# A change to a kernel

A Trainium2 kernel in Tile. Each change is traced through the code before it is run; then its result is given, and at the end why.

## The inputs

From the reference program:

~~~python
kernel_name = 'mk_decoder_preln_d1_seqx_r2_07b9dd'
~~~

The reference program's inputs, by name, type and shape:

~~~text
x: float32 [2, 2048, 512]
ctx_1024: float32 [2, 154, 512]
L0_attn_w_qkv: float32 [512, 1536]
L0_attn_proj_matrix: float32 [16, 32, 128]
L0_attn_w_out: float32 [512, 512]
L0_attn_b_out: float32 [512]
L0_xattn_Wq: float32 [512, 512]
L0_xattn_bq: float32 [512]
L0_xattn_Wk: float32 [512, 512]
L0_xattn_bk: float32 [512]
L0_xattn_Wv: float32 [512, 512]
L0_xattn_bv: float32 [512]
L0_xattn_Wo: float32 [512, 512]
L0_xattn_bo: float32 [512]
L0_ffn_router_w: float32 [512, 8]
L0_ffn_w_gate: float32 [8, 512, 256]
L0_ffn_w_up: float32 [8, 512, 256]
L0_ffn_w_down: float32 [8, 256, 512]
L0_ffn_ws_gate: float32 [512, 512]
L0_ffn_ws_up: float32 [512, 512]
L0_ffn_ws_down: float32 [512, 512]
~~~

## The kernel

This version passes the check below. Parts that the changes do not touch are left out, as marked.

~~~python
import math
from contextlib import ExitStack
import concourse.bass as bass
import concourse.tile as tile
from concourse import mybir
from concourse.masks import make_identity
from concourse._compat import with_exitstack
F32 = mybir.dt.float32
FR = mybir.dt.float32r
AF = mybir.ActivationFunctionType
ALU = mybir.AluOpType
AX = mybir.AxisListType
PSUM = bass.MemoryType.PSUM
DRAM = bass.MemoryType.DRAM
P = 128
D = 512
NC = D // P
H = 16
HD = 32
FEAT = 128
TB = 512
NT = TB // P
E = 8
TOPK = 6
F = 256
NF = F // P
LN_EPS = 1e-5
Z_EPS = 1e-8
LAG = 3
SC = 4
GROUP = 2
# ... lines 32 to 58 left out
):
    nc = tc.nc
    tokens = x.shape[0]
    nblk = tokens // TB
    bpb = nblk // batches
    keys = ctx_t.shape[1] // batches
    const = ctx.enter_context(tc.tile_pool(name="const", bufs=1))
    big = ctx.enter_context(tc.tile_pool(name="big", bufs=17))
    work = ctx.enter_context(tc.tile_pool(name="work", bufs=4))
    small = ctx.enter_context(tc.tile_pool(name="small", bufs=4))
    ps = ctx.enter_context(tc.tile_pool(name="ps", bufs=8 - SC, space=PSUM))
    sc = ctx.enter_context(tc.tile_pool(name="sc", bufs=SC, space=PSUM))
    dram = ctx.enter_context(tc.tile_pool(name="dram", bufs=1, space=DRAM))
    summed_up = ctx.enter_context(ExitStack())
    rows = ctx.enter_context(ExitStack())
    rowp = rows.enter_context(tc.tile_pool(name="rowp", bufs=1, side="right"))
    kvp = summed_up.enter_context(tc.tile_pool(name="kvp", bufs=4, side="right"))
    attending = ctx.enter_context(ExitStack())
    early = attending.enter_context(tc.tile_pool(name="early", bufs=5))
    ident = const.tile([P, P], F32, name="ident")
    make_identity(nc, ident)
    power = const.tile([P, 1], F32, name="power")
    nc.gpsimd.memset(power, -0.5)
    ones = const.tile([P, HD], F32, name="ones")
    nc.gpsimd.memset(ones, 1.0)
    def chunked(w):
        return w.rearrange("(c p) n -> p c n", p=P)
    def bank(name):
        return ps.tile([P, 512], F32, tag="ps", name=name)
    def eight(shape, dtype, name):
        return big.tile(shape, dtype, tag="b8", name=name)
    def half(name, dtype=F32):
        return work.tile([P, 512], dtype, tag="kp", name=name, bufs=9)
    def pair_of(name, n=TB):
        return work.tile([P, 2, n], FR, tag="hl", name=name, bufs=4)
    def tile_of(d, b, t):
        at = b * TB + t * P
        return d[at : at + P, :]
    def load_row(d, name):
        row = rowp.tile([P, D], F32, tag="row", name=name)
        nc.sync.dma_start(out=row, in_=d.to_broadcast([P, D]))
        return row
    def low(dst, src, hi, eng=None):
        (eng or nc.vector).tensor_tensor(dst, src, hi.bitcast(F32), ALU.subtract)
    def load_weight(w, name):
        raw = eight([P, NC, w.shape[1]], F32, f"raw_{name}")
        for k in range(NC):
            nc.sync.dma_start(out=raw[:, k], in_=w[k * P : (k + 1) * P, :])
        return [raw[:, k] for k in range(NC)]
    def split_weight(raw, name, busy=False):
        hi = eight([P, NC, D], FR, f"{name}_hi")
        lo = eight([P, NC, D], FR, f"{name}_lo")
        for k in range(NC):
            if isinstance(raw, list):
                part = raw[k]
            else:
                part = load_tile(raw, 0, k, name)
            if busy:
                nc.gpsimd.tensor_scalar(hi[:, k], part, 1.0, None, ALU.mult)
            else:
                nc.scalar.copy(hi[:, k], part)
            low(lo[:, k], part, hi[:, k], nc.gpsimd if busy or k % 2 else nc.vector)
        return hi, lo
    TERMS = ((0, 0), (1, 0), (0, 1))
    def product(dst, pairs):
        todo = [(a[i], b[j]) for a, b in pairs for i, j in TERMS]
        for n, (a, b) in enumerate(todo):
            nc.tensor.matmul(dst, lhsT=a, rhs=b, start=n == 0, stop=n == len(todo) - 1)
            yield
    def project(dst, w, col, src):
        return product(
            dst,
            [
                (
                    (w[0][:, k, col : col + P], w[1][:, k, col : col + P]),
                    (src[0][:, k, :], src[1][:, k, :]),
                )
                for k in range(NC)
            ],
        )
    def times(dst, src, t, w):
        rows = slice(t * P, (t + 1) * P)
        return product(
            dst,
            [
                ((src[0][:, k, rows], src[1][:, k, rows]), (w[0][:, k, :], w[1][:, k, :]))
                for k in range(w[0].shape[1])
            ],
        )
    class Dense:
        def __init__(self):
            self.waiting = []
            self.timed = []
        def add(self, *parts):
            self.waiting += parts
        def after(self, n, do):
            self.timed.append([n, do])
        def tick(self):
            for timer in self.timed:
                timer[0] -= 1
            due = [t for t in self.timed if t[0] <= 0]
            self.timed = [t for t in self.timed if t[0] > 0]
            for _, do in due:
                do()
        def fill(self, n=None):
            while (self.waiting or self.timed) and (n is None or n > 0):
                if self.waiting:
                    try:
                        next(self.waiting[0])
                    except StopIteration:
                        self.waiting.pop(0)
                        continue
                self.tick()
                n = n and n - 1
        def run(self):
            while self.waiting:
                self.fill(1)
        def until(self, made, key):
            while key not in made:
                self.fill(1)
    dense = Dense()
    class Columns:
        first = True
        def batch(self):
            self.first = True
        def matmul(self, *args, **kw):
            ins = nc.tensor.matmul(*args, **kw)
            tc.keep_in_program_order(ins)
    columns = Columns()
    def fl(k, f):
        return int((k + 1) * f + 1e-6) - int(k * f + 1e-6)
    def normalize(xs, name, xn=None, pinned=False):
        xn = xs if xn is None else xn
        st = small.tile([P, 6], F32, tag="st", name=f"st_{name}")
        mv = small.tile([P, 2], F32, tag="mv", name=f"mv_{name}")
        sd = small.tile([P, 1], F32, tag="sd", name=f"sd_{name}")
        rs = small.tile([P, 1], F32, tag="rs", name=f"rs_{name}")
        stats = nc.vector.bn_stats(st, xs)
        if pinned:
            tc.keep_in_program_order(stats)
        nc.vector.bn_aggr(mv, st)
        with tc.high_priority():
            nc.gpsimd.tensor_scalar(sd, mv[:, 1:2], LN_EPS, None, ALU.add)
            nc.gpsimd.tensor_tensor(rs, sd, power, ALU.pow)
        nc.vector.tensor_scalar(xn, xs, mv[:, 0:1], rs, ALU.subtract, ALU.mult)
        return xn
    def transposed(xn, xt, t, name):
        pt = ps.tile([P, NC, P], F32, tag="ps", name=f"pt_{name}")
        for c in range(NC):
            nc.tensor.transpose(pt[:, c, :], xn[:, c * P : (c + 1) * P], ident)
        rows = slice(t * P, (t + 1) * P)
        nc.scalar.copy(xt[0][:, :, rows], pt)
        low(xt[1][:, :, rows], pt, xt[0][:, :, rows])
    def layernorm(d, b, at, xts, name):
        made = {}
        def values(t):
            if t == 0:
                xts[b] = new_xt(f"{name}{b}")
            made[t] = normalize(load_tile(d, at, t, f"{name}{b}_"), f"{name}{b}_{t}")
            yield from ()
        def turn(t):
            transposed(made.pop(t), xts[b], t, f"{name}{b}_{t}")
            yield
            yield
        return [values(t) for t in range(NT)], [turn(t) for t in range(NT)]
    def new_xt(name):
        return [eight([P, NC, TB], FR, f"{n}_{name}") for n in ("xh", "xl")]
    def load_tile(d, b, t, name):
        xs = work.tile([P, D], F32, tag="xs", name=f"xs{name}{b}_{t}", bufs=5)
        nc.sync.dma_start(out=xs, in_=tile_of(d, b, t))
        return xs
    def stack(dst, d, parts=(0, 1, 0)):
        for r, part in enumerate(parts):
            nc.sync.dma_start(
                out=dst[r * HD : (r + 1) * HD].bitcast(F32),
                in_=d[part].rearrange("(h d) n -> d h n", d=HD),
            )
    def store_pair(d, hl):
        nc.sync.dma_start(out=d.rearrange("r p n -> p r n"), in_=hl.bitcast(F32))
    def out_tile(name, src, dst, row, parts, w):
        xs = work.tile([P, D], F32, tag="xs", name=f"xr_{name}", bufs=5)
        nc.sync.dma_start(out=xs, in_=src)
        nc.gpsimd.tensor_tensor(xs, xs, row, ALU.add)
        po = bank(f"po_{name}")
        yield from product(po, [(part, (w[0][:, c, :], w[1][:, c, :])) for c, part in enumerate(parts)])
        nc.vector.tensor_tensor(xs, xs, po, ALU.add)
        dense.after(8, lambda: nc.sync.dma_start(out=dst, in_=xs))
    x1 = [dram.tile([TB, D], F32, name=f"x1_{b}") for b in range(nblk)]
    x2 = [dram.tile([TB, D], F32, name=f"x2_{b}") for b in range(nblk)]
    xts = {0: new_xt("a0")}
    xs = [half(f"xs{t}") for t in range(NT)]
    for t in range(NT):
        nc.sync.dma_start(out=xs[t], in_=tile_of(x, 0, t))
    wk = load_weight(w_qkv[:, D : 2 * D], "wk")
    for t in range(NT):
        normalize(xs[t], f"a0_{t}")
    wv = load_weight(w_qkv[:, 2 * D :], "wv")
    raw = wk
    wk = [eight([P, NC, D], FR, f"wk_{i}") for i in ("hi", "lo")]
    for t in range(NT):
        pt = ps.tile([P, NC, P], F32, tag="ps", name=f"pt_a0_{t}")
        for c in range(NC):
            nc.tensor.transpose(pt[:, c, :], xs[t][:, c * P : (c + 1) * P], ident)
        hi, lo = (h[:, :, t * P : (t + 1) * P] for h in xts[0])
        a = nc.scalar.copy(hi, pt)
        b = nc.vector.tensor_tensor(lo, pt, hi.bitcast(F32), ALU.subtract)
        c = nc.scalar.copy(wk[0][:, t], raw[t])
        d = (nc.gpsimd if t % 2 else nc.vector).tensor_tensor(wk[1][:, t], raw[t], wk[0][:, t].bitcast(F32), ALU.subtract)
    praw = eight([3 * HD, H * FEAT], F32, "praw")
    for r in range(3):
        nc.sync.dma_start(out=praw[r * HD : (r + 1) * HD], in_=proj)
    wv = split_weight(wv, "wv")
    pst = eight([3 * HD, H * FEAT], FR, "pst")
    nc.vector.tensor_copy(pst, praw)
    rest = slice(2 * HD, 3 * HD)
    low(pst[rest], praw[rest], pst[rest])
    wq = split_weight(load_weight(w_qkv[:, :D], "wq"), "wq")
    kvs, kszs, pkvs, kaccs, made_kv = [], [], [], [], []
    qd = [[dram.tile([2, P, TB], F32, name=f"qd{b}_{c}") for c in range(NC)] for b in range(nblk)]
    stks, vas, kps = {}, {}, {}
    def to_heads(hl, d, src):
        nc.scalar.copy(hl[:, 0], src)
        low(hl[:, 1], src, hl[:, 0])
        store_pair(d, hl)
    def features(src, name, e=None):
        e = half(f"e_{name}") if e is None else e
        nc.scalar.activation(e, src, AF.Relu, scale=-1.0)
        nc.scalar.activation(e, e, AF.Exp, scale=-1.0)
        nc.vector.scalar_tensor_tensor(e, src, 0.0, e, ALU.max, ALU.add)
        return e
    def key_chunk(b, c):
        pk = bank(f"pk{b}_{c}")
        yield from project(pk, wk, c * P, xts[b])
        kd = dram.tile([2, P, TB], F32, tag=f"kd{c}", name=f"kd{b}_{c}", bufs=2)
        to_heads(pair_of(f"khl{b}_{c}"), kd, pk)
        def read():
            stks[b, c] = eight([3 * HD, 4, TB], FR, f"kst{b}_{c}")
            stack(stks[b, c], kd)
        dense.after(8, read)
    def value_tile(b, t):
        if t == 0:
            vas[b] = eight([P, NT, D], F32, f"va{b}")
        pv = bank(f"pv{b}_{t}")
        yield from times(pv, xts[b], t, wv)
        nc.scalar.copy(vas[b][:, t], pv)
    def query_chunk(b, c):
        pq = bank(f"pq{b}_{c}")
        yield from project(pq, wq, c * P, xts[b])
        to_heads(pair_of(f"qhl{b}_{c}"), qd[b][c], pq)
    def key_features(b, c, t):
        if (b % bpb, c, t) == (0, 0, 0):
            bt = b // bpb
            kaccs.append(eight([P, H * FEAT], F32, f"kacc{bt}"))
            nc.gpsimd.memset(kaccs[bt], 0.0)
        rows = slice(t * P, (t + 1) * P)
        pp = sc.tile([P, 4, FEAT], F32, tag="sc", name=f"pp{b}_{c}_{t}")
        for h in range(4):
            head = slice((4 * c + h) * FEAT, (4 * c + h + 1) * FEAT)
            nc.tensor.matmul(
                pp[:, h], lhsT=stks[b, c][:, h, rows], rhs=pst[:, head], start=True, stop=True
            )
        kp = features(pp.rearrange("p h f -> p (h f)"), f"k{b}_{c}_{t}")
        acc = kaccs[b // bpb][:, c * 512 : (c + 1) * 512]
        nc.gpsimd.tensor_tensor(acc, acc, kp, ALU.add)
        kps[b, c, t] = kp
    def key_values(b, c, t):
        bt = b // bpb
        if len(pkvs) == bt:
            pkvs.append(ps.tile([P, NC, FEAT], F32, tag="ps", name=f"pkv{bt}"))
            made_kv.append(0)
        kp = kps.pop((b, c, t))
        for h in range(4):
            col = (4 * c + h) * HD
            columns.matmul(
                pkvs[bt][h * HD : (h + 1) * HD, c, :],
                lhsT=vas[b][:, t, col : col + HD],
                rhs=kp[:, h * FEAT : (h + 1) * FEAT],
                start=made_kv[bt] == 0,
                stop=b % bpb == bpb - 1 and t == NT - 1,
                skip_group_check=True,
            )
        made_kv[bt] += 1
        if made_kv[bt] == bpb * NC * NT:
            summary(bt)
    def summary(bt):
        kvt = work.tile([P, NC, FEAT], F32, tag="kp", name=f"kvt{bt}", bufs=9)
        nc.vector.tensor_copy(kvt, pkvs[bt])
        pt = ps.tile([P, NC, P], F32, tag="ps", name=f"ptkv{bt}")
        for c in range(NC):
            nc.tensor.transpose(pt[:, c, :], kvt[:, c, :], ident)
        kvs.append(kvp.tile([P, H, HD], F32, tag="kv", name=f"kv{bt}"))
        nc.vector.tensor_copy(
            kvs[bt].rearrange("p h d -> p (h d)"), pt.rearrange("p c n -> p (c n)")
        )
        ksz = kvp.tile([P, NC, 4, HD], F32, tag="kv", name=f"ksz{bt}")
        nc.gpsimd.memset(ksz, 0.0)
        kszs.append(ksz)
        pks = bank(f"pks{bt}")
        for c in range(NC):
            nc.tensor.matmul(
                pks[c * HD : (c + 1) * HD, :],
                lhsT=ones,
                rhs=kaccs[bt][:, c * 512 : (c + 1) * 512],
                start=True,
                stop=True,
            )
        ks = half(f"ks{bt}")
        nc.vector.tensor_copy(ks, pks)
        dense.fill(0)
        pt = ps.tile([P, 4, P], F32, tag="ps", name=f"ptks{bt}")
        for h in range(4):
            nc.tensor.transpose(pt[:, h, :], ks[:, h * FEAT : (h + 1) * FEAT], ident)
        for c in range(NC):
            nc.vector.tensor_copy(ksz[:, c, :, c : c + 1], pt[:, :, c * HD : c * HD + 1])
    for b in range(nblk):
        ln, tr = layernorm(x, b + 1, b + 1, xts, "a") if b + 1 < nblk else ([], [])
        dense.add(key_chunk(b, 0), value_tile(b, 0), value_tile(b, 1), key_chunk(b, 1))
        dense.add(value_tile(b, 2), *ln[:1], value_tile(b, 3), *ln[1:2], key_chunk(b, 2), *ln[2:3])
        dense.add(*tr[:1], query_chunk(b, 0), *ln[3:], *tr[1:2], key_chunk(b, 3))
        dense.add(*tr[2:3], query_chunk(b, 1), *tr[3:], query_chunk(b, 2), query_chunk(b, 3))
    qsts, qps, pds, nums, numd, zrs, zds, ats = {}, {}, {}, {}, {}, {}, {}, {}
    def load_queries(b, c):
        qsts[b, c] = eight([3 * HD, 4, TB], FR, f"qst{b}_{c}")
        stack(qsts[b, c], qd[b][c])
    def query_features(b, c, h):
        head = slice((4 * c + h) * FEAT, (4 * c + h + 1) * FEAT)
        pp = sc.tile([P, TB], F32, tag="sc", name=f"pqp{b}_{c}_{h}")
        nc.tensor.matmul(pp, lhsT=pst[:, head], rhs=qsts[b, c][:, h, :], start=True, stop=True)
        e = None
        if b < bpb and h:
            e = early.tile([P, TB], F32, tag="eq", name=f"eq{b}_{c}_{h}")
        qps[b, c, h] = features(pp, f"q{b}_{c}_{h}", e)
    def numerators(b, c):
        if c == 0:
            if b < bpb:
                numd[b] = dram.tile([P, NC, TB], F32, name=f"numd{b}")
            else:
                nums[b] = eight([P, NC, TB], F32, f"num{b}")
        pn = bank(f"pn{b}_{c}")
        for h in (3, 2, 1, 0):
            columns.matmul(
                pn[h * HD : (h + 1) * HD, :],
                lhsT=kvs[b // bpb][:, 4 * c + h, :],
                rhs=qps[b, c, h],
                start=True,
                stop=True,
            )
        if b < bpb:
            num = half(f"num{b}_{c}")
            nc.vector.tensor_copy(num, pn)
            dense.after(8, lambda: nc.sync.dma_start(out=numd[b][:, c], in_=num))
        else:
            nc.vector.tensor_copy(nums[b][:, c], pn)
    def denominators(b, c):
        if c == 0:
            pds[b] = bank(f"pd{b}")
        for h in range(4):
            columns.matmul(
                pds[b][h * HD : (h + 1) * HD, :],
                lhsT=kszs[b // bpb][:, c, h, :],
                rhs=qps.pop((b, c, h)),
                start=c == 0,
                stop=c == NC - 1,
                skip_group_check=True,
            )
        if c == NC - 1:
            reciprocals(b, pds.pop(b))
    def reciprocals(b, pd):
        den = half(f"den{b}")
        nc.vector.tensor_scalar(den, pd, Z_EPS, None, ALU.add)
        dd = dram.tile([4, NC, TB], F32, name=f"dd{b}")
        for h in range(4):
            nc.sync.dma_start(out=dd[h], in_=den[h * HD : h * HD + NC, :])
        z = small.tile([P, H * TB // P], F32, tag="z", name=f"z{b}", bufs=1)
        flat = "h c n -> (h c n)"
        zd = dram.tile([4, NC, TB], F32, name=f"zd{b}")
        def turned():
            nc.sync.dma_start(out=z, in_=dd.rearrange(flat).rearrange("(p n) -> p n", p=P))
        def stored():
            tc.keep_in_program_order(nc.vector.reciprocal(z, z))
            nc.sync.dma_start(out=zd.rearrange(flat).rearrange("(p n) -> p n", p=P), in_=z)
        dense.after(10, turned)
        dense.after(18 if b < nblk - 1 else 24, stored)
        zds[b] = zd
    def load_numerators(b):
        nums[b] = eight([P, NC, TB], F32, f"num{b}")
        nc.gpsimd.dma_start(out=nums[b], in_=numd[b])
    def load_reciprocals(b, c):
        two = pair_of(f"zr{b}_{c}").bitcast(F32)
        for h in range(4):
            nc.sync.dma_start(
                out=two[h * HD : (h + 1) * HD],
                in_=zds[b][h : h + 1, c : c + 2].to_broadcast([HD, 2, TB]),
            )
        for i in range(2):
            zrs[b, c + i] = two[:, i]
    def attended(b, c):
        if c == 0:
            ats[b] = [eight([P, NC, TB], FR, f"at{b}_{i}") for i in range(2)]
        at = nums[b][:, c]
        nc.gpsimd.tensor_tensor(at, at, zrs.pop((b, c)), ALU.mult)
        nc.scalar.copy(ats[b][0][:, c], at)
        low(ats[b][1][:, c], at, ats[b][0][:, c])
    def attention_out(b, t):
        if not 0 <= b < nblk:
            return
        rows = slice(t * P, (t + 1) * P)
        hi, lo = ats[b]
        parts = [(hi[:, c, rows], lo[:, c, rows]) for c in range(NC)]
        yield from out_tile(f"a{b}_{t}", tile_of(x, b, t), tile_of(x1[b], 0, t), bout, parts, wout)
    scale = 1.0 / math.sqrt(HD)
    heads_rows = 4 * keys
    nj = -(-heads_rows // P)
    pairs = []
    for h in range(4):
        for j in range(nj):
            first, last = max(h * keys, j * P), min((h + 1) * keys, (j + 1) * P)
            if first < last:
                pairs.append((h, j, first - j * P, last - j * P, first - h * keys))
    order = sorted(range(len(pairs)), key=lambda i: ([p[0] for p in pairs[:i]].count(pairs[i][0]), i))
    nkeys = batches * keys
    bq_sb = const.tile([P, NC], F32, name="bq_sb")
    bk_sb = const.tile([P, NC], F32, name="bk_sb")
    nc.sync.dma_start(out=bq_sb, in_=bq)
    nc.sync.dma_start(out=bk_sb, in_=bk)
    ckd = [dram.tile([2, P, nkeys], F32, name=f"ckd{c}") for c in range(NC)]
    vd = [dram.tile([keys, D], F32, name=f"vd{bt}") for bt in range(batches)]
    ct = []
    def context_load():
        craw = eight([P, NC, nkeys], F32, "craw")
        nc.sync.dma_start(out=craw, in_=chunked(ctx_t))
        for i in range(2):
            ct.append(eight([P, NC, nkeys], FR, f"ct{i}"))
        nc.scalar.copy(ct[0], craw)
        low(ct[1], craw, ct[0], nc.gpsimd)
    def context_key(c, w):
        pk = bank(f"xpk{c}")[:, :nkeys]
        yield from project(pk, w, c * P, ct)
        kf = half(f"kf{c}")[:, :nkeys]
        nc.vector.tensor_scalar(kf, pk, bk_sb[:, c : c + 1], scale, ALU.add, ALU.mult)
        hl = pair_of(f"xkhl{c}", nkeys)
        nc.scalar.copy(hl[:, 0], kf)
        low(hl[:, 1], kf, hl[:, 0])
        store_pair(ckd[c], hl)
    def context_value(bt, first, w, row):
        n = min(P, keys - first)
        at = bt * keys + first
        pv = bank(f"xpv{bt}_{first}")
        yield from product(
            pv[:n, :],
            [
                (
                    (ct[0][:, k, at : at + n], ct[1][:, k, at : at + n]),
                    (w[0][:, k, :], w[1][:, k, :]),
                )
                for k in range(NC)
            ],
        )
        v = half(f"v{bt}_{first}")
        nc.vector.tensor_tensor(v[:n], pv[:n, :], row[:n], ALU.add)
        nc.sync.dma_start(out=vd[bt][first : first + n], in_=v[:n])
    ksts, vbds = {}, {}
    def load_keys(bt, c):
        ksts[bt, c] = res.tile([3 * HD, 4, keys], FR, tag="keys", name=f"xkst{bt}_{c}", bufs=4)
        for r, part in enumerate((0, 0, 1)):
            nc.gpsimd.dma_start(
                out=ksts[bt, c][r * HD : (r + 1) * HD].bitcast(F32),
                in_=ckd[c][part].rearrange("(h d) n -> d h n", d=HD)[
                    :, :, bt * keys : (bt + 1) * keys
                ],
            )
    def load_values(bt):
        vbd = vbp.tile([P, NC, len(pairs), HD], F32, tag="vbd", name=f"vbd{bt}")
        nc.gpsimd.memset(vbd, 0.0)
        for i, (h, _, r0, r1, key) in enumerate(pairs):
            nc.sync.dma_start(
                out=vbd[r0:r1, :, i, :],
                in_=vd[bt][key : key + r1 - r0].rearrange("k (c h d) -> k c h d", c=NC, h=4)[
                    :, :, h, :
                ],
            )
        vbds[bt] = vbd
    qts, xsts, es, atts, cxs = {}, {}, {}, {}, {}
    def cross_query(b, c):
        if b >= nblk:
# ... lines 544 to 552 left out
        d = dram.tile([2, P, TB], F32, tag=f"xqd{c}", name=f"xqd{b}_{c}", bufs=2)
        store_pair(d, hl)
        def read():
            xsts[b, c] = eight([3 * HD, 4, TB], FR, f"xst{b}_{c}")
            stack(xsts[b, c], d)
        dense.after(18, read)
    def scores(b, c, t):
        name = f"{b}_{c}_{t}"
        bt = b // bpb
        nb = small.tile([P, 4], F32, tag="nb", name=f"nb{name}")
        sm = small.tile([P, 4], F32, tag="sm", name=f"sm{name}")
        e = work.tile([P, 4, keys], F32, tag="kp", name=f"xe{name}", bufs=9)
        for g in range(2):
            two = slice(2 * g, 2 * g + 2)
            psc = sc.tile([P, 2, keys], F32, tag="sc", name=f"psc{name}_{g}")
            for i in range(2):
                h = 2 * g + i
                nc.tensor.matmul(
                    psc[:, i],
                    lhsT=xsts[b, c][:, h, t * P : (t + 1) * P],
                    rhs=ksts[bt, c][:, h, :],
                    start=True,
                    stop=True,
                )
            nc.vector.tensor_reduce(nb[:, two], psc, AX.X, ALU.max, negate=True)
            for i in range(2):
                h = 2 * g + i
# ... lines 580 to 586 left out
    def turn(b, c, t):
        whole = nj - 1
        left = heads_rows - whole * P
        if t == 0:
            atts[b, c] = (
                eight([P, whole, TB], F32, f"att{b}_{c}"),
                half(f"rest{b}_{c}"),
                ps.tile([P, NT, P], F32, tag="ps", name=f"tail{b}_{c}"),
# ... lines 595 to 597 left out
        pt = ps.tile([P, whole, P], F32, tag="ps", name=f"xpt{b}_{c}_{t}")
# ... lines 599 to 607 left out
    def values(b, c):
# ... lines 609 to 613 left out
        for i in order:
# ... lines 615 to 617 left out
            nc.tensor.matmul(
# ... lines 619 to 622 left out
                stop=seen[h] == total - 1,
                skip_group_check=True,
            )
            seen[h] += 1
        nc.scalar.copy(cxs[b][0][:, c], pc)
        low(cxs[b][1][:, c], pc, cxs[b][0][:, c])
    def cross_out(b, t):
        if b < 0:
            return
        hi, lo = cxs[b]
        rows = slice(t * P, (t + 1) * P)
        parts = [(hi[:, c, rows], lo[:, c, rows]) for c in range(NC)]
        yield from out_tile(f"x{b}_{t}", tile_of(x1[b], 0, t), tile_of(x2[b], 0, t), bor, parts, xwo)
# ... lines 636 to 639 left out
    rw = const.tile([P, NC, HD], F32, name="rw")
    nc.gpsimd.memset(rw, 0.0)
    nc.sync.dma_start(out=rw[:, :, :E], in_=chunked(router_w))
    before = const.tile([P, E, E], F32, name="before")
# ... lines 644 to 654 left out
    def expert_ahead(b):
        made = {}
        def values(t):
            xs = load_tile(x2[b], 0, t, f"f{b}_")
            made[t] = normalize(xs, f"f{b}_{t}", pinned=b > 1)
            yield from ()
        def turn(t):
            if t == 0:
                raws[b] = eight([P, NC, TB], F32, f"xt{b}")
            pt = sc.tile([P, NC, P], F32, tag="sc", name=f"ptf{b}_{t}")
            xn = made.pop(t)
            for c in range(NC):
                nc.tensor.transpose(pt[:, c, :], xn[:, c * P : (c + 1) * P], ident)
            nc.scalar.copy(raws[b][:, :, t * P : (t + 1) * P], pt)
            yield
            yield
            if t == NT - 1 and b > 1:
                dense.after(16, lambda: route(b))
        return [values(t) for t in range(NT)], [turn(t) for t in range(NT)]
    def route(b):
        pl = sc.tile([P, TB], F32, tag="sc", name=f"pl{b}")
        for k in range(NC):
            nc.tensor.matmul(
                pl[k * HD : (k + 1) * HD, :],
                lhsT=rw[:, k, :],
                rhs=raws[b][:, k, :],
                start=True,
                stop=True,
                skip_group_check=True,
            )
        ls = half(f"ls{b}")
        nc.vector.tensor_copy(ls, pl)
        dense.after(22, lambda: rank(b, ls))
    def rank(b, ls):
        gates[b] = small.tile([P, NT, E], F32, tag="gates", bufs=4, name=f"gates{b}")
        pr = sc.tile([P, NT, NC, HD], F32, tag="sc", name=f"pr{b}")
# ... lines 691 to 695 left out
        def little(tag, shape):
            return small.tile(shape, F32, tag=tag, name=f"{tag}{b}", bufs=1)
# ... lines 698 to 710 left out
        both = half(f"gteq{b}").rearrange("p (i t e j) -> p i t e j", i=2, t=NT, e=E)
        gt, eq = both[:, 0], both[:, 1]
        nc.vector.tensor_tensor(gt, other, mine, ALU.is_gt)
        nc.vector.tensor_tensor(eq, other, mine, ALU.is_equal)
        nc.gpsimd.tensor_tensor(eq, eq, before.unsqueeze(1).to_broadcast([P, NT, E, E]), ALU.mult)
        nc.gpsimd.tensor_tensor(gt, gt, eq, ALU.add)
        nc.vector.tensor_reduce(rk, gt, AX.X, ALU.add)
        nc.vector.scalar_tensor_tensor(gates[b], rk, float(TOPK), s, ALU.is_lt, ALU.mult)
        if b >= GROUP:
            dense.after(60, lambda: store_gates(b))
    gated = {g: dram.tile([E, GROUP, TB], F32, name=f"gated{g}") for g in range(GROUP, nblk, GROUP)}
    def store_gates(b):
        pgt = sc.tile([P, NT, P], F32, tag="sc", name=f"pgt{b}")
        for t in range(NT):
            nc.tensor.transpose(pgt[:E, t, :], gates[b][:, t, :], ident)
        gt = half(f"gt{b}")
        nc.scalar.copy(gt[:E], pgt[:E].rearrange("e t n -> e (t n)"))
        g = b - b % GROUP
        nc.sync.dma_start(out=gated[g][:, b - g, :], in_=gt[:E])
# ... lines 730 to 732 left out
    NP = 7
    KH = NC // 2
    quarter = [P, 2, KH, P]
    DH = D // 2
    LAST = len(todo3) - 1
    wdl = dram.tile([P, 2, NF, D], F32, name="wdl")
    ORDER = (0, 1, 5, 6, 2, 3, 4)
    wds = [dram.tile([P, NP, 2, DH], F32, name=f"wds{u}") for u in range(len(units))]
    wqs = [
        [dram.tile([P, 2, 2, 2, KH, P], F32, name=f"wqs{u}_{j}") for j in range(4)]
# ... lines 743 to 746 left out
    def load_unit(n):
# ... lines 748 to 753 left out
        if n:
            rawd = late.tile([P, NF, D], F32, tag="rd", name=f"rd{n}", bufs=1)
# ... lines 756 to 759 left out
    def summed(a, b, op, name, shape, eager):
        s = half(name)
        s = s.rearrange("p (g k n) -> p g k n", g=2, k=KH) if len(shape) == 4 else s
        if eager:
            nc.vector.tensor_tensor(s, a, b, op)
        else:
            held(nc.gpsimd.tensor_tensor(s, a, b, op))
        return s
    def prepare(n, j):
# ... lines 769 to 779 left out
        else:
# ... lines 781 to 800 left out
            many = len(ops)
            dense.after(
                8,
                lambda: nc.sync.dma_start(out=wqs[u][j][:, :many], in_=pair[:, :many].bitcast(F32)),
            )
        if j == 2 and n < len(units):
# ... lines 807 to 810 left out
            def store():
                for s, (h, f) in ((0, (0, 0)), (1, (0, 1)), (4, (1, 1))):
                    nc.sync.dma_start(
                        out=wds[u][:, ORDER.index(s)],
                        in_=wd[:, :, f, h * DH : (h + 1) * DH].bitcast(F32),
                    )
            dense.after(12, store)
            if u == todo3[LAST][1]:
                dense.after(12, lambda: nc.sync.dma_start(out=wdl, in_=wd.bitcast(F32)))
        yield from ()
    def down_sums(n):
# ... lines 822 to 824 left out
        def total(dst, x, y, op):
            nc.gpsimd.tensor_tensor(dst, x, y, op)
# ... lines 827 to 834 left out
        def store():
            for i in range(2):
                at = 2 + 2 * i
                nc.sync.dma_start(out=wds[n][:, at : at + 2], in_=pair[:, i].bitcast(F32))
        dense.after(10, store)
        yield from ()
    def tokens_part(g, s):
        lo, hi = slice(0, KH), slice(KH, NC)
        def less(dst, a, b):
            if g:
                held(nc.gpsimd.tensor_tensor(dst, a, b, ALU.subtract))
            else:
                nc.vector.tensor_tensor(dst, a, b, ALU.subtract)
# ... lines 848 to 866 left out
    def products(n):
        g = todo3[n][0][0]
        banks, s1, u2, u3 = [None] * 2, [None] * 2, [None] * 2, [None] * 2
        def part(s):
            w, xop = wops.pop((n, s)), xops[g, s]
            first = s in (0, 2, 5)
            for i in range(2):
# ... lines 874 to 877 left out
                for m, (k, (p, q)) in enumerate(todo):
                    nc.tensor.matmul(
# ... lines 880 to 883 left out
                        stop=m == len(todo) - 1,
                        skip_group_check=True,
                    )
                    yield
# ... lines 888 to 906 left out
    def activated(n, i, f, dst, gate, up):
        nc.scalar.activation(dst, gate, AF.Silu)
        nc.vector.tensor_tensor(dst, dst, up, ALU.mult)
        if len(units) <= n < LAST:
            hidden(n, i, f, dst)
            return
        pair = pair_of(f"hp{n}_{i}_{f}")
        nc.scalar.copy(pair[:, 0], dst)
        low(pair[:, 1], dst, pair[:, 0], nc.gpsimd if i else nc.vector)
        hts[n, i, f] = pair[:, 0], pair[:, 1]
    hraw, hops, grows, dops, sumaccs = {}, {}, {}, {}, {}
    def load_gates(n):
        if len(units) <= n < len(todo3) and units[todo3[n][1]][3] is not None:
            group, e = todo3[n]
            grows[n] = []
            for j in range(GROUP):
                row = work.tile([P, TB], F32, tag="xs", name=f"gr{n}_{j}", bufs=5)
                nc.sync.dma_start(
                    out=row, in_=gated[group[0]][e : e + 1, j, :].to_broadcast([P, TB])
                )
                grows[n].append(row)
    def split(dst, src, eng):
        nc.scalar.copy(dst[0], src)
        low(dst[1], src, dst[0], eng)
# ... lines 931 to 952 left out
    def load_down(n, half):
        if n == LAST:
            wdown[n] = eight([P, 2, NF, D], FR, f"wd{n}")
            nc.sync.dma_start(out=wdown[n].bitcast(F32), in_=wdl)
            return
        d = eight([P, 4 - half, 2, DH], FR, f"wdo{n}_{half}")
        nc.sync.dma_start(
            out=d.bitcast(F32), in_=wds[todo3[n][1]][:, 4 * half : min(NP, 4 * half + 4)]
        )
        for k in range(4 - half):
            dops[n, ORDER[4 * half + k]] = d[:, k]
    def down_products(n):
# ... lines 965 to 967 left out
        def part(s):
            if s == 0 and u == 0:
                for j in range(2):
                    sumaccs[g, j] = late.tile([P, 2, 2, TB], F32, tag="acc", name=f"sum{g}_{j}", bufs=2)
                sumaccs[g] = late.tile([P, 2, TB], F32, tag="rd", name=f"sum{g}", bufs=1)
            w, t = dops.pop((n, s)), hops.pop((n, s))
            new = s in (0, 5, 2)
            for i in range(2):
                if new:
                    banks[i] = sc.tile([P, TB], F32, tag="sc", name=f"pf{n}_{s}_{i}")
                for m, (p, q) in enumerate(TERMS):
                    nc.tensor.matmul(
# ... lines 980 to 983 left out
                        stop=m == len(TERMS) - 1,
                        skip_group_check=True,
                    )
                    yield
# ... lines 988 to 1004 left out
    def finished(g, j):
        b = g + j
        xb = []
        def part(t):
            if t == 0:
                xb.append(eight([P, NT, D], F32, f"xo{b}"))
                nc.sync.dma_start(out=xb[0], in_=x2[b].rearrange("(t p) d -> p t d", p=P))
            pt = sc.tile([P, NC, P], F32, tag="sc", name=f"pto{b}_{t}")
            for c in range(NC):
                nc.tensor.transpose(
                    pt[:, c, :], sumaccs[g, j][:, c // 2, c % 2, t * P : (t + 1) * P], ident
                )
            yield
            yield
            o = xb[0][:, t]
            nc.vector.tensor_tensor(o, o, pt.rearrange("p c n -> p (c n)"), ALU.add)
            if b + GROUP < nblk:
                nc.sync.dma_start(out=tile_of(out, b, t), in_=o)
            else:
                accs[b] = xb[0]
        return [part(t) for t in range(NT)]
    def load_accs(group):
        for b in group:
            accs[b] = late.tile([P, NT, D], F32, tag="acc", name=f"acc{b}", bufs=2)
            for t in range(NT):
                nc.sync.dma_start(out=accs[b][:, t, :], in_=tile_of(x2[b], 0, t))
        yield from ()
    def down(n, i):
        group, u = todo3[n]
        b = group[i]
        e = units[u][3]
        wd = wdown[n]
        pairs = [hts.pop((n, i, f)) for f in range(NF)]
        for t in range(NT):
            rows = slice(t * P, (t + 1) * P)
            pf = sc.tile([P, D], F32, tag="sc", name=f"pf{u}_{b}_{t}")
            yield from product(
                pf,
                [
                    ((s[0][:, rows], s[1][:, rows]), (wd[:, 0, f, :], wd[:, 1, f, :]))
                    for f, s in enumerate(pairs)
                ],
            )
            acc = accs[b][:, t, :]
            if e is None:
                nc.vector.tensor_tensor(acc, acc, pf, ALU.add)
            else:
                nc.vector.scalar_tensor_tensor(
                    acc, pf, gates[b][:, t, e : e + 1], acc, ALU.mult, ALU.add
                )
            if u == len(units) - 1:
                nc.sync.dma_start(out=tile_of(out, b, t), in_=acc)
    todo = []
    chunks = [(b, c) for b in range(nblk) for c in range(NC)]
    shift = 2
    per = NC * NT
    def query_step(m):
        at, h = divmod(m, 4)
        if at < bpb * NC:
            if h == 0 and at + 1 < bpb * NC:
                load_queries(*chunks[at + 1])
            query_features(*chunks[at], h)
    def sums_step(m):
        columns.batch()
        ready = len(todo) if m >= (nblk - bpb) * per - shift else len(todo) - LAG + 1
        for i in reversed(range(ready)):
            key_values(*todo.pop(i))
        at, h = divmod(m, 4)
        if m >= 0 and at and h == 3:
            numerators(*chunks[at - 1])
            denominators(*chunks[at - 1])
    for n in range(nblk * per):
        b, c, t = n // per, n // NT % NC, n % NT
        dense.fill(58 if n == 0 else fl(n, 9.25) if n < 32 else fl(n, 9.5))
        if (b, c, t) == (nblk - 1, 0, 0):
            context_load()
        if (b, c, t) == (nblk - 1, 1, 0):
            xwk = split_weight(wk_t, "xwk")
            dense.add(*(context_key(i, xwk) for i in range(NC)))
        if (b, c, t) == (nblk - 1, 2, 0):
            xwv = split_weight(wv_t, "xwv")
            bvr = half("bvr")
            nc.sync.dma_start(out=bvr, in_=bv.to_broadcast([P, D]))
            for bt in range(batches):
                dense.add(*(context_value(bt, at, xwv, bvr) for at in range(0, keys, P)))
        if (b, c, t) == (nblk - 1, 3, 0):
            load_numerators(0)
            load_reciprocals(0, 0)
            bout = load_row(b_out, "bout")
        dense.until(stks, (b, c))
        key_features(b, c, t)
        todo.append((b, c, t))
        m = n - bpb * per - shift
        if m == -4:
            load_queries(0, 0)
        if m >= 0:
            query_step(m)
        if n % 2 and len(todo) > LAG:
            sums_step(m)
    for m in range((nblk - bpb) * per - shift, (nblk - bpb) * per + NT):
        dense.fill(5)
        query_step(m)
        if m % 2:
            sums_step(m)
        if m % 4 == 1:
            load_queries(*chunks[bpb * NC])
    attending.close()
    res = attending.enter_context(tc.tile_pool(name="res", bufs=1))
    wout = split_weight(w_out, "wout")
    steps = chunks[bpb * NC :]
    ahead = {n if n < 13 else n + 2: ((n - 1) // 2, (n - 1) % 2 * 2) for n in range(1, 15)}
    for n in range(len(steps) + 1):
        if n < len(steps):
            b, c = steps[n]
            if n + 1 < len(steps):
                load_queries(*steps[n + 1])
        for i in range(2):
            if n in ahead:
                attended(ahead[n][0], ahead[n][1] + i)
        if n + 1 in ahead:
            load_reciprocals(*ahead[n + 1])
        if n in ahead and ahead[n][1]:
            whole = ahead[n][0]
            if whole < nblk - 2:
                dense.add(*(attention_out(whole, t) for t in range(NT)))
            if whole + 1 < bpb:
                load_numerators(whole + 1)
        if n == 7:
            ln, tr = layernorm(x1[0], 0, 0, qts, "x")
            dense.add(*ln[:3])
            ln = ln[3:]
        if n == 8:
            dense.add(*tr[:1], *ln, *tr[1:])
        if n == 11:
            dense.add(*(cross_query(0, i) for i in range(NC)))
        for i in range(2):
            if n < len(steps):
                query_features(b, c, 2 * i)
                query_features(b, c, 2 * i + 1)
            dense.fill(fl(2 * n + i, 13 if n < 12 else 14))
            if n and i:
                columns.batch()
                numerators(*steps[n - 1])
                denominators(*steps[n - 1])
        if n == 10:
            xwq = split_weight(wq_t, "xwq")
        if n == 11:
            for i in range(NC):
                load_keys(0, i)
    summed_up.close()
    vbp = attending.enter_context(tc.tile_pool(name="vbp", bufs=1, side="right"))
    steps = [(b, c, t) for b in range(nblk) for c in range(NC) for t in range(NT)]
    for n in range(len(steps) + LAG + 1):
        if n < len(steps):
            b, c, t = steps[n]
            k = NT * c + t
            dense.until(xsts, (b, c))
            scores(b, c, t)
            if b == 0:
                if k == 0:
                    load_values(0)
                if k in (NC - 1 + 0, NC + 1 + 0):
                    load_reciprocals(nblk - 1, k - 0 - NC + 1)
                if NC + 0 <= k < 2 * NC + 0:
                    attended(nblk - 1, k - NC - 0)
                if k == 8:
                    bor = load_row(bo, "bor")
                    xwo = split_weight(wo_t, "xwo")
            if b == 0 and k == 0:
                ln, tr = layernorm(x1[1], 1, 0, qts, "x")
                outs = [[attention_out(nblk - i, t) for t in range(NT)] for i in (2, 1)]
                new = [cross_query(1, i) for i in range(NC)]
                kinds = {"L": ln, "a": outs[0], "T": tr, "b": outs[1], "q": new}
                dense.add(*(kinds[x].pop(0) for x in "LLLaTLTaTTaaqbqbqbqb"))
            if k == LAG + 0 and b:
                outs = [cross_out(b - 1, i) for i in range(NT)]
                new = [cross_query(b + 1, i) for i in range(NC)]
                if b + 1 < nblk:
                    ln, tr = layernorm(x1[b + 1], b + 1, 0, qts, "x")
                    kinds = {"L": ln, "o": outs, "T": tr, "q": new}
                    dense.add(*(kinds[x].pop(0) for x in "LLLoTLoTTToqoqqq"))
                else:
                    dense.add(outs[0], tr[0], ln[3], outs[1], *tr[1:])
            if b == nblk - 1 and k == 1:
                ln, tr = expert_ahead(0)
                dense.add(*ln[:3])
                load_unit(0)
            if b == nblk - 1 and k == 9:
                ln, tr = expert_ahead(1)
                ready = products(0)
                dense.add(prepare(0, 0), *ln[:3], tokens_part(0, 0), tokens_part(0, 1))
                dense.add(tr[0], ready[0], ln[3], *tr[1:], ready[1], *outs[2:])
            dense.fill(fl(k, 9.5 if b == 0 else 7.75 if b < nblk - 1 else 5.5))
            if b % bpb == bpb - 1 and b + 1 < nblk and c > 0 and t == 1:
                load_keys(b // bpb + 1, c - 1)
            if b % bpb == 0 and b and k == 0:
                load_keys(b // bpb, NC - 1)
        if LAG <= n < len(steps) + LAG:
            turn(*steps[n - LAG])
        if n > LAG:
            b, c, t = steps[n - LAG - 1]
            if t == NT - 1:
                values(b, c)
                if c == NC - 1 and (b + 1) % bpb == 0 and b + 1 < nblk:
                    load_values((b + 1) // bpb)
    def routed(b):
        route(b)
        yield from ()
    outs = [cross_out(nblk - 1, t) for t in range(NT)]
    dense.add(outs[0], routed(0), routed(1), outs[1], prepare(0, 1), tokens_part(0, 2), outs[2])
    dense.add(tokens_part(0, 3), outs[3], ready[2])
    dense.fill()
    attending.close()
    rows.close()
    late = ctx.enter_context(tc.tile_pool(name="late", bufs=2))
    uses = []
    for n in range(len(units), len(todo3) + 1):
        before_it = n - 1 >= len(units)
        if n < len(todo3):
            uses.append((n, "w", 0))
        if before_it:
            uses.append((n, "d", 0))
        if n < len(todo3):
            uses += [(n, "w", 1), (n, "w", 2)]
        if before_it and n <= LAST:
            uses.append((n, "d", 1))
        if n < len(todo3):
            uses.append((n, "w", 3))
    loaded = [0]
    def load_until(n, kind, j, more):
        if (n, kind, j) not in uses:
            return
        upto = min(uses.index((n, kind, j)) + 1 + more, len(uses))
        while loaded[0] < upto:
            m, k, i = uses[loaded[0]]
            loaded[0] += 1
            if k == "w":
                yield from prepare(m, i)
            else:
                load_down(m - 1, i)
        yield from ()
    MORE = 3
    for n, (group, u) in enumerate(todo3):
        early_group = n < len(units)
        g = group[0]
        more = group[-1] + 1 < nblk
        ahead = [[], []]
        if u == len(units) - 2 and more:
            ahead = [expert_ahead(b) for b in range(group[-1] + 1, group[-1] + 3)]
        parts = products(n) if n else ready
# ... lines 1255 to 1328 left out
):
# ... lines 1330 to 1332 left out
    def arr(a):
        return np.ascontiguousarray(np.asarray(a))
    def transposed(a):
        return np.ascontiguousarray(np.asarray(a).T)
# ... lines 1337 to 1363 left out
    for name, a in given.items():
        arrays[f"in_{name}"] = a
        aps[name] = nc.dram_tensor(f"in_{name}", a.shape, F32, kind="ExternalInput").ap()
    out = nc.dram_tensor("out_0", (batches * seq, d), F32, kind="ExternalOutput").ap()
    with tile.TileContext(nc, schedule_with_timeline_sim=True) as tc:
        decoder_layer(tc, **aps, out=out, batches=batches)
    r = run_bass_kernel_spmd(nc, [arrays], core_ids=[0])
    return r.results[0]["out_0"].reshape(batches, seq, d)
~~~

## The check

Each version is built for the chip and then run in the instruction-level simulator with its race detector on. The run must end, and the outputs must be finite and agree with the reference within bounds. A version can fail by a data race, a semaphore race, a deadlock, NaN or inf, wrong values, a read of memory that it has not written, or a refusal by the build. The simulator fills memory that was never written with NaN and refuses most reads of bytes that still belong to an earlier tile. Tile gives a tile its slot at its first write; tiles of one tag take their slots in the order in which the code first writes them, while other ready work may be reordered; a deadlock over slots is found when the kernel is built.

## Change 1, to the kernel above

~~~diff
--- before.py
+++ after.py
@@ -235,8 +235,12 @@
             )
     def store_pair(d, hl):
         nc.sync.dma_start(out=d.rearrange("r p n -> p r n"), in_=hl.bitcast(F32))
+    open_early = [True]
     def out_tile(name, src, dst, row, parts, w):
-        xs = work.tile([P, D], F32, tag="xs", name=f"xr_{name}", bufs=5)
+        if open_early:
+            xs = early.tile([P, D], F32, tag="eq", name=f"xr_{name}")
+        else:
+            xs = work.tile([P, D], F32, tag="xs", name=f"xr_{name}", bufs=5)
         nc.sync.dma_start(out=xs, in_=src)
         nc.gpsimd.tensor_tensor(xs, xs, row, ALU.add)
         po = bank(f"po_{name}")
@@ -438,7 +442,7 @@
             tc.keep_in_program_order(nc.vector.reciprocal(z, z))
             nc.sync.dma_start(out=zd.rearrange(flat).rearrange("(p n) -> p n", p=P), in_=z)
         dense.after(10, turned)
-        dense.after(18 if b < nblk - 1 else 24, stored)
+        dense.after(26 if b < nblk - 1 else 24, stored)
         zds[b] = zd
     def load_numerators(b):
         nums[b] = eight([P, NC, TB], F32, f"num{b}")
@@ -1108,8 +1112,6 @@
             sums_step(m)
         if m % 4 == 1:
             load_queries(*chunks[bpb * NC])
-    attending.close()
-    res = attending.enter_context(tc.tile_pool(name="res", bufs=1))
     wout = split_weight(w_out, "wout")
     steps = chunks[bpb * NC :]
     ahead = {n if n < 13 else n + 2: ((n - 1) // 2, (n - 1) % 2 * 2) for n in range(1, 15)}
@@ -1149,6 +1151,9 @@
         if n == 10:
             xwq = split_weight(wq_t, "xwq")
         if n == 11:
+            open_early.clear()
+            attending.close()
+            res = attending.enter_context(tc.tile_pool(name="res", bufs=1))
             for i in range(NC):
                 load_keys(0, i)
     summed_up.close()
~~~

### Trace

1. The hunks in order.
- `out_tile`: a list `open_early = [True]` is added. While it is non-empty, `xs` comes from `early`, tag `eq`, [128, 512] F32, 2 KiB per partition, 5 slots. Otherwise it comes from `work` tag `xs` as before.
- `reciprocals`: the `stored` delay goes from 18 to 26 ticks for b < nblk-1. It touches `z` (1 slot) and `zd`.
- After the m loop: the close of `attending` (pool `early`) and the opening of `res` are removed.
- At n == 11 of the second loop: `open_early.clear()`, `attending.close()` and the opening of `res`, before `load_keys(0, i)`.

2. Sizes. `ahead` covers blocks 0 to 6 with keys up to 16, and the loop runs to `len(steps)`. This fits 16 steps, nblk = 8, bpb = 4, two batches, per = 16 and NC = NT = 4.

3. New names. `early` is opened before `out_tile` is ever called. `res` is first used in `load_keys`, and the first call is `load_keys(0, i)` at n == 11, just after the assignment. The name resolves.

4. Pool order and space. `early` is the last default-side pool opened, and nothing else opens on that side before n == 11. `kvp` and `rowp` are on the right. `early` and `res` still never coexist, so no sum grows.

5. Are the old `eq` users done? `query_features` takes `early` only for b < bpb, in the first phase. The last denominators for block 3 are issued at m = 67, the last trip. In the second loop b >= 4, so only `out_tile` takes `eq` slots, and at most a few of the five are live. This raises no slot cycle.

6. Is the 26-tick delay still before each load in program order? The tight case is block 5. `denominators(5, 3)` runs at n = 8 after its fills. `load_reciprocals(5, 0)` runs at n = 10, before its fills, because `ahead[11]` is (5, 0). Between them are the two fills of n = 9, 13 + 13 = 26 ticks. The timer reaches 0 on the last one, so `stored` is issued before the read. Block 6 ends at n = 12 and loads at n = 14, with 28 ticks at n = 13. Block 4 ends at n = 4 and loads at n = 8. Block 3 ends at m = 67, and its timer ends within n = 0 or 1, with the load at n = 6. Blocks 0 to 2 have more room. The order holds, without a spare tick for block 5.

7. Does every `out_tile` that took an `early` slot finish before the close at n == 11? `attention_out` for blocks 0 to 5 is added at n = 2, 4, 6, 8, 10, 12. Each tile's product has 4 pairs times 3 terms = 12 yields, so a block is 48 units. Each n below 12 supplies `fl(.., 13)` twice, 26 units.

8. What is left in `dense` before n = 0? Demand is 8 × 144 for keys, values and queries, plus 7 × 8 for turns, giving 1208. Context keys add 48, and context values 24 if keys <= 128: 1280. Supply is 58 + 287 + 912 + 6 × 5 = 1287. The queue is empty. With keys above 128, 24 more units leave at most 17, which the 52 units of n = 0 and 1 absorb. Either way n = 2 starts with no waiting work.

9. Middle trips. n = 2 and 3 supply 52 for 48, so the queue empties, and n = 4 and 5 are alike. For n = 6 and 7, `ln[:3]` is added; `values` in `layernorm` yields nothing, so the queue empties again.

10. n = 8 adds 48 for block 3, and then `dense.add(*tr[:1], *ln, *tr[1:])`, four turns of two yields, 8 units. Demand is 56 and supply over n = 8 and 9 is 52. Turns 2 and 3 remain, 4 units.

11. n = 10 adds 48 for block 4 behind those 4, making 52. The fills of n = 10 and 11 supply 4 × 13 = 52. At n = 11 `cross_query` is added behind them, so it takes nothing first.

12. Is consuming all 52 units enough? In `fill`, `next(self.waiting[0])` returns at a yield, then `n` is decremented. `product` yields after its last matmul too. The lines after `yield from product(...)` run only on a thirteenth `next`. After unit 52, `attention_out(4, 3)` is suspended at its twelfth yield. Not yet issued are `nc.vector.tensor_tensor(xs, xs, po, ALU.add)` and the store through `dense.after(8, ...)`.

13. Then n == 11 runs `attending.close()` with this `xs` still needed. `open_early.clear()` affects only later calls; the suspended generator keeps its `early` tile. `res` opens over the released space, and `load_keys(0, 0..3)` writes four `keys` tiles by DMA from the GpSimd queue.

14. At n = 12 the first fill resumes the generator: VectorE reads and writes `xs` in the closed pool, and eight ticks later a DMA reads it into `x1[4]`. The earlier tile (4, 2) is clear: its tail ran on the first unit of (4, 3), and its 8 ticks expired within the remaining units. So exactly one tile crosses the close, on every schedule, since the count is made in Python.

15. After the close, `attention_out(5, t)` begins at n = 12 and takes `work` tag `xs`. That part is sound. Parts of `cross_query` and `turn` are left out, but they stand behind the failing tile and cannot alter the count.

16. Weighing. The delay change and the names hold. The fault is the `xs` of `attention_out(4, 3)`, read and written after `early` is closed and its bytes handed to `res`. The Trainium skill does not say how the builder treats such a late access. It could be refused at build time or ordered behind the release, but by the printed lines the bytes belong to another tile when the add and the store read them. The forecast is a failure as an access to memory that is no longer the tile's own.

Verdict before the run: it reads memory that it has not written, or goes out of bounds (chance of passing: 17 in 100).

### Result

The version passed the check.

## Why change 1 passed

A near version produced NaN or inf:

~~~text
NonfiniteError: zd5_6077 has 32768 nan elements, 100%
~~~

From that version to this one:

~~~diff
--- before.py
+++ after.py
@@ -443,5 +443,5 @@
             nc.sync.dma_start(out=zd.rearrange(flat).rearrange("(p n) -> p n", p=P), in_=z)
         dense.after(10, turned)
-        dense.after(36 if b < nblk - 1 else 24, stored)
+        dense.after(26 if b < nblk - 1 else 24, stored)
         zds[b] = zd
     def load_numerators(b):
~~~

The tightest place is the read of `zds[5]`. `denominators(5, 3)` runs at the end of n = 8 and arms `stored`; `load_reciprocals(5, 0)` is issued at n = 10 before that trip's fills. Between them lie only the two fills of n = 9, 13 + 13 = 26 ticks. The line `dense.after(26 if b < nblk - 1 else 24, stored)` expires on the last tick, so the store to `zd` precedes the read in program order, and Tile orders the pair.

With 36 the store came after the read, which found memory never written. The message names `zd5`, and its 32768 elements equal one broadcast read, 32 × 2 × 512. Block 6 has 28 ticks, so 36 would miss there too (not run alone).

The rule comes from the code and the message: Tile orders a read only behind writes traced before it.

The `early` tile of `attention_out(4, 3)` does outlive `attending.close()`. Likely its slot's release depends on every traced access, later ones included, so the `keys` writes wait for the add and the store. The run shows acceptance, not that mechanism. The outcome on a chip is not run.

The trace in hindsight. Step 6 reached the deciding count, 26 ticks with none to spare, and closed it correctly. Steps 8 to 14 recount as written: 52 units are supplied, and the tail of `attention_out(4, 3)` runs at n = 12, after `attending.close()`. Step 15 is loose: `attention_out(5, t)` is added at n = 12 but stands behind the four `cross_query` generators added at n = 11, so it may begin later; it takes `work` tag `xs` either way.

Step 16 went wrong. It took "the bytes belong to another tile when the add and the store read them" from the Python order of the close. That treats the close as the moment of release, while admitting that the builder's treatment was unknown. The kernel is traced first and scheduled on leaving `with tile.TileContext(...)`; a tile's release depends on all its accessors, so an access traced after the close can still hold back the next owner.

The check still open was whether that wait could form a cycle. The Pool add on `xs` is traced before the close. What remains is the VectorE add and a sync-queue store, and neither needs `load_keys`. That pointed to a pass.

To carry over. When a change delays a store through a tick counter, count the ticks to the first read of that buffer for the tightest block. When a pool's close moves, ask whether the late accesses still hold back the next owner and whether that wait can form a cycle, before calling the bytes stale.
